# A change to a kernel

A Trainium2 kernel in raw Bass. Each change is traced through the code before it is run; then its result is given, and at the end why.

## The inputs

From the reference program:

~~~python
kernel_name = 'mk_xattn_ffn_d2_seqx_r8_fd53e4'
~~~

The reference program's inputs, by name, type and shape:

~~~text
x: float32 [4, 256, 256]
ctx_1024: float32 [4, 256, 128]
fside_BxSx2_0: float32 [4, 256, 2]
L0_xattn_in_proj_w: float32 [256, 128]
L0_xattn_conv_w: float32 [256, 1, 4]
L0_xattn_conv_b: float32 [256]
L0_xattn_x_proj_w: float32 [40, 256]
L0_xattn_dt_proj_w: float32 [256, 8]
L0_xattn_dt_proj_b: float32 [256]
L0_xattn_A_log: float32 [256, 16]
L0_xattn_D: float32 [256]
L0_ffn_w_gate: float32 [8, 256]
L0_ffn_w1: float32 [8, 704, 256]
L0_ffn_w2: float32 [8, 256, 704]
L0_ffn_w3: float32 [8, 704, 256]
L1_xattn_Wq: float32 [256, 256]
L1_xattn_Wkv: float32 [128, 512]
L1_xattn_Wout: float32 [256, 256]
L1_xattn_bout: float32 [256]
L1_ffn_ln_w: float32 [256]
L1_ffn_ln_b: float32 [256]
L1_ffn_W1: float32 [1024, 256]
L1_ffn_b1: float32 [1024]
L1_ffn_W2: float32 [256, 1024]
L1_ffn_b2: float32 [256]
~~~

## The kernel

This version passes the check below. Parts that the changes do not touch are left out, as marked.

~~~python
from contextlib import ExitStack
from functools import partial
import numpy as np
import concourse.bass as bass
from concourse import mybir
P = 128
B, L, H = 4, 256, 256
T = B * L
NT = T // P
CTX = 128
DI, NST, DTR, TAPS = 256, 16, 8, 4
ND = DI // P
PADL = L + TAPS - 1
E, I = 8, 704
IC = I // 2
KI = (I + P - 1) // P
SLOT_TILES = (2 * T + E * (P - 1)) // P
NHEAD, HD = 32, 8
HPU = 4
UNITS = B * NHEAD // HPU
HS = 32
F = 4 * H
BLK = 32
LUTN = 129
WSCALE = 256.0
SPLIT = 704
# ... lines 27 to 32 stand in the diff
I32, U32 = mybir.dt.int32, mybir.dt.uint32
ALU = mybir.AluOpType
ACT = mybir.ActivationFunctionType
AX = mybir.AxisListType
LOG1P = ((1.0093576, 1.1060659), (-0.08225361, 3.257479), (-1.4247395, 2.7021122), (-2.3216915, 0.43240824))
# ... lines 38 to 46 left out
CON, CON_N = _columns(("ident", P), ("lut", LUTN), ("lut_key", LUTN), ("expert_order", NT * E),
                      ("tile_index", SLOT_TILES + 1), ("ones", E), ("freq", NT * 8), ("rope_sign", NT * 8))
# ... lines 49 to 52 left out
def need(eng, sem, value):
    if not isinstance(value, int) or value > 0:
        eng.wait_ge(sem, value)
# ... lines 56 to 74 left out
def rounds_of(eng, count, late, step, turn, peel):
    loops = (count - peel) // turn
    for r in range(peel):
        step(r, r % turn)
    if loops:
        with eng.Fori(0, loops) as v:
            for j in range(turn):
                step(v * turn + (peel + j), (peel + j) % turn)
    for r in range(peel + loops * turn, count + late):
        step(r, r % turn)
def place_of(i):
# ... lines 86 to 91 stand in the diff
            if 0 <= r - late < count:
# ... lines 93 to 100 stand in the diff
        def sem(name):
            return ctx.enter_context(nc.semaphore(name))
        ps = ctx.enter_context(nc.psum_tensor("ps", [P, 8, 512], F32))
        xa = sb("resid", [P, NT, H])
        zrow = sb("zeros", [P, H])
        xn = sb("normed", [P, NT, H])
        ctxt = sb("ctx_t", [P, T])
        mixp = sb("mix_params", [P, MIX_N])
        dtp = sb("dt_proj", [P, DI])
        routep = sb("route_params", [P, ROUTE_N])
        cons = sb("constants", [P, CON_N])
        cons16 = sb("constants16", [P, 3 * P], F16)
        identb = sb("ident_b", [P, P], BF16)
        w1q = sb("w1_quant_t", [P, 2, F], BF16)
        w2q = sb("w2_quant_t", [P, F // P, H], BF16)
        stats = sb("stats", [P, NT, 6])
        mv = sb("mean_var", [P, NT, 2])
# ... lines 118 to 124 stand in the diff
        ang2 = sb("angles_reduced", [P, 2 * NT * 8])
        sin8 = sb("signed_sin", [P, NT * 8])
        rope_s = sb("rope_scratch", [P, H])
# ... lines 128 to 134 stand in the diff
        chunks_h = weights[:, 0:E * W13E].bitcast(F16).rearrange("p (i n two) -> p i n two", n=SPLIT, two=2)
        NSPLIT = E * W13E // SPLIT
        w2s = weights[:, E * W13E:].rearrange("p (e j n) -> p e j n", e=E, j=KI)
        class Carve:
            def __init__(self, base, at=0):
                self.base, self.at = base, at
            def __call__(self, n, dt=F32):
                words = n if dt in (F32, I32, U32) else (n + 1) // 2
# ... lines 143 to 146 left out
        def col(table, tensor, name, a=0, b=None):
            lo, hi = table[name]
            return tensor[:, lo + a:(hi if b is None else lo + b)]
        ident = col(CON, cons, "ident")
# ... lines 151 to 154 left out
        bcst = c(T, BF16)
        u = c(ND * T).rearrange("p (d t) -> p d t", d=ND)
        dts = c(ND * T).rearrange("p (d t) -> p d t", d=ND)
        dtu = c(ND * T).rearrange("p (d t) -> p d t", d=ND)
        decay = [c(T) for _ in range(4)]
        state = [c(T) for _ in range(4)]
        mixed_y = [c(T) for _ in range(ND)]
        acoef = c(ND * NST)
        c = Carve(work)
        crow = [c(T) for _ in range(2)]
        dtl = c(T)
        c2 = Carve(weights, EARLY * W13E + 16 * P)
        c2.at = EARLY * W13E + 16 * P + T // 2 + 3 * ND * T
        xpad = c2(ND * B * PADL).rearrange("p (d b l) -> p d b l", d=ND, b=B)
        conv = c2(ND * T).rearrange("p (d t) -> p d t", d=ND)
        c3 = Carve(weights, EARLY * W13E + 16 * P + T // 2 + 3 * ND * T)
        sp_abs, sp_exp, sp_relu, *sp_squares = (c3(ND * T).rearrange("p (d t) -> p d t", d=ND) for _ in range(5))
        sp_squares += [sp_abs, Carve(work, 4 * T)(ND * T).rearrange("p (d t) -> p d t", d=ND)]
        c3b = Carve(work, 3 * T)
        rem = c3b(T)
        in_x, in_mix, in_misc, in_con, in_late, in_ffnw, out_done = map(
# ... lines 176 to 188 stand in the diff
            sem, ("xproj_mm", "bc_top", "dtl_copied", "dt_mm", "sp_parts", "bc_split", "dt_ready", "a_ready"))
        b_mm, c_mm, c_copied, decay_done, drive_done, scan_done, prod_done, y_mm = map(
            sem, ("b_mm", "c_mm", "c_copied", "decay_done", "drive_done", "scan_done", "prod_done", "y_mm"))
        gate_done, gated, yt_mm, mixed = map(sem, ("gate_done", "gated", "yt_mm", "mixed"))
        xnt_mm, xnt_copied, logit_mm, picked, rank_mm = map(
            sem, ("xnt_mm", "xnt_copied", "logit_mm", "picked", "rank_mm"))
        wt_mm, wt_copied, wquant = map(sem, ("wt_mm", "wt_copied", "wquant"))
        row_in = [sem(f"row_in{i}") for i in range(HELD)]
        row_out = [sem(f"row_out{i}") for i in range(2)]
        row_mm, rowt_copied, up_mm, silu_done, h_done, ht_mm, ht_copied, down_mm, down_copied = map(
# ... lines 199 to 222 stand in the diff
        c = Carve(work)
        rt = [c(NT * E) for _ in range(12)]
        rt_lut = c(NT * LUTN)
        mask16 = c(NT * E, F16)
        small = [c(NT) for _ in range(6)]
        cum = c(4 * E)
        texp = c((SLOT_TILES + 1) * E)
        xnt_at = c.at
        xnt = c(2 * T).rearrange("p (k t) -> p k t", k=2)
        c = Carve(work, xnt_at)
        table = cons[:, CON["lut"][0]:CON["lut"][0] + H]
        xg = [c(2 * H, F16)] + [a.bitcast(F16) for a in (rope_s[:], zrow[:], table)]
        xgt = [c(4 * P, F16) for _ in range(2)]
        silu_h = [c(I) for _ in range(2)]
        hbuf = [c(KI * P) for _ in range(2)]
# ... lines 238 to 250 stand in the diff
        c = Carve(work)
        ht = [c(KI * P).rearrange("p (j s) -> p j s", j=KI) for _ in range(2)]
        yrow = [c(H) for _ in range(2)]
        assert c.at <= xnt_at
        rounded = [Carve(work, 4 * T + 64 + b * SPLIT // 2)(SPLIT, F16) for b in range(5)]
        rounded_late = Carve(mixp)(SPLIT, F16)
# ... lines 257 to 260 left out
        assert PER * SPLIT == W13E
        PIECES = [("scale", 0), ("round", 0)]
        for i in range(1, NSCAN):
            PIECES += [("scale", i), ("round", i), ("place", i - 1)]
        PIECES.append(("place", NSCAN - 1))
# ... lines 266 to 272 stand in the diff
        kst = c(UNITS * 2 * P, F16).rearrange("p (u t r) -> p u t r", u=UNITS, t=2)
        vst = c(UNITS * 2 * P).rearrange("p (u t r) -> p u t r", u=UNITS, t=2)
        rope_b = c(NT * H)
        orec = [c(4 * 2 * HPU) for _ in range(2)]
        rope_at = c.at
        rope_a = c(NT * H)
        xnt3 = c(2 * T).rearrange("p (k t) -> p k t", k=2)
# ... lines 280 to 284 left out
        c = Carve(work)
        TURN = 6
        qkt = [c(6 * P, F16) for _ in range(TURN)]
# ... lines 288 to 296 left out
        hqt = c(2 * T, BF16).rearrange("p (k t) -> p k t", k=2)
# ... lines 298 to 308 left out
        bank16 = [ps[:, b, :].bitcast(F16) for b in range(8)]
# ... lines 310 to 315 left out
        QUANT_FROM = 12
        VB, KB = (6, 7, 0, 3), (1, 2, 4, 5)
        QD = 2
        def of_units(st, t):
            return st.rearrange("p (b g) t (j r) -> p b g t j r", b=B, r=HS)[:, t // 2, :, t % 2]
        @block.sync
        def _(sp):
            sp.dma_start(ctxt[:], ctx_t).then_inc(in_mix, 16)
            sp.dma_start(mixp[:], mix).then_inc(in_mix, 16)
            sp.dma_start(dtp[96:96 + DTR, :], dt_proj).then_inc(in_mix, 16)
            sp.dma_start(xa[:], x.rearrange("(t p) h -> p t h", p=P)).then_inc(in_x, 16)
            sp.dma_start(sel, bc_select).then_inc(in_misc, 16)
            sp.dma_start(cons[:], con).then_inc(in_con, 16)
            sp.dma_start(cons16[:], con16).then_inc(in_con, 16)
            sp.dma_start(identb[:], ident_b).then_inc(in_con, 16)
            sp.dma_start(routep[:], route).then_inc(in_con, 16)
            if upto >= 2:
                def load_w13(e, loaded=in_w13):
                    sp.dma_start(w13s[:, e].rearrange("p m k n -> p (m k n)"), w13[e]).then_inc(loaded, 16)
                def load_w2(e):
                    sp.dma_start(w2s[:, e].rearrange("p j n -> p (j n)"), w2[e]).then_inc(in_w2, 16)
                for e in range(EARLY):
                    load_w13(e)
# ... lines 339 to 345 stand in the diff
                    load_w13(e, in_w13_late)
                store_normed(0)
                load_w2(0)
                store_normed(1)
                for e in range(1, E - 4):
                    load_w2(e)
                sp.wait_ge(row_in[0], 16)
# ... lines 353 to 371 stand in the diff
                sp.wait_ge(out_done, 16)
            else:
                for t in range(NT):
                    if t < LAST:
                        sp.wait_ge(f2_done, t + 1)
                    else:
                        sp.wait_ge(f2_last, t - LAST + 1)
                    sp.dma_start(out[t * P:(t + 1) * P, :], xa[:, t, :]).then_inc(out_done, 16)
                sp.wait_ge(out_done, 16 * NT)
        @block.gpsimd
        def _(pool):
# ... lines 383 to 390 left out
            def low_w(k):
                for i in range(NSCAN):
                    if ROUND_AT[i] == k:
                        pool.wait_ge(w_hi, i + 1)
                        nc.gpsimd.tensor_tensor(chunks_h[:, i, :, 1], chunks[:, i, :], rounded[i % 5], ALU.subtract) \
# ... lines 396 to 400 left out
            def split_piece(i):
# ... lines 402 to 404 left out
                nc.gpsimd.tensor_tensor(chunks_h[:, i, :, 1], chunks[:, i, :], rounded_late, ALU.subtract)                   .then_inc(w_lo, 1)
# ... lines 406 to 408 left out
            def gather_rows(i):
                if i >= HELD:
                    pool.wait_ge(row_mm, held_until(i))
                if place_of(i) == 3:
                    pool.wait_ge(gates_done, 1)
                pool.indirect_dma_start(
# ... lines 415 to 421 stand in the diff
            for i in range(NSCAN, NSPLIT):
                split_piece(i)
                if i - NSCAN < HELD - 3:
                    gather_rows(4 + i - NSCAN)
            for i in range(HELD + 1, HELD + TURNED):
                gather_rows(i)
            steps = [0]
            def rope_link(ins):
# ... lines 430 to 435 stand in the diff
            for t in range(NT):
                k = xn[:, t, :].rearrange("p (h r) -> p h r", r=HD)
                a = mixp[:, 0:H].rearrange("p (h r) -> p h r", r=HD)
# ... lines 439 to 464 stand in the diff
            pool.wait_ge(stack_zero, 2)
            def stack_q(t):
                pool.wait_ge(q_raw, (t - QD) // 2 + 1)
                q = rope_a[:, t * H:(t + 1) * H].rearrange("p (h r) -> p h r", r=HD)
                a = rope_s[:].rearrange("p (h r) -> p h r", r=HD)
                b = rope_b[:, t * H:(t + 1) * H].rearrange("p (h r) -> p h r", r=HD)
                cs = ang[:, 64 + t * 8:72 + t * 8].unsqueeze(1).broadcast_to([P, NHEAD, HD])
                sn = sin8[:, t * 8:t * 8 + 8].unsqueeze(1).broadcast_to([P, NHEAD, HD])
# ... lines 473 to 478 left out
                dst = of_units(qst, t)
                q = rope_a[:, t * H:(t + 1) * H].rearrange("p (g j r) -> p g j r", g=8, r=HD)
                nc.gpsimd.tensor_copy(dst[:, :, :, 0:8], q).then_inc(pq_step, 1)
                nc.gpsimd.tensor_copy(dst[:, :, :, 16:24], q).then_inc(pq_step, 1)
                pool.wait_ge(pq_step, 6 * (t - QD) + 6)
                nc.gpsimd.tensor_tensor(dst[:, :, :, 8:16], q, dst[:, :, :, 0:8], ALU.subtract) \
# ... lines 485 to 489 left out
            def copy_v(n, b):
                need(pool, pv_mm, n - 1)
                nc.gpsimd.tensor_copy(vu[b % 2], vst[:, bass.ds(n, 1)].rearrange("p a t r -> p (a t) r")) \
                  .then_inc(v_unit, 1)
                if isinstance(n, int) and n in (1, 3, 5):
# ... lines 495 to 499 left out
            nc.gpsimd.tensor_tensor(xa[:], xa[:], col(LATE, late_s, "bout").unsqueeze(1).broadcast_to([P, NT, H]),
                                    ALU.add).then_inc(bout_added, 1)
# ... lines 502 to 504 left out
            pool.wait_ge(bout_added, 1)
            bias_chain = [0]
            def bias_link(ins):
                bias_chain[0] += 1
                ins.then_inc(bias_step, 1)
                pool.wait_ge(bias_step, bias_chain[0])
# ... lines 511 to 515 left out
            nc.gpsimd.memset(thirty_second, 1.0 / 32).then_inc(bias_split, 1)
            def finish(t, b):
                pool.wait_ge(f2_rounded, t + 1)
                nc.gpsimd.tensor_tensor(r4[b], f2[b], xb[:, t, :], ALU.add).then_inc(f2_chain, 1)
                pool.wait_ge(f2_chain, t + 1)
                nc.gpsimd.tensor_tensor(xa[:, t, :], xa[:, t, :], r4[b], ALU.add).then_inc(f2_done, 1)
            unrolled(LAST, [(0, lambda t: finish(t, t % 2))])
        @block.tensor
        def _(pe):
# ... lines 525 to 560 left out
            def add_y(k):
# ... lines 562 to 570 left out
                for h in range(2):
                    if k == STEPS - 1:
                        pe.wait_ge(last_prod, h + 1)
# ... lines 574 to 605 left out
            def project_ctx(g, bank, first, done):
# ... lines 607 to 609 left out
                last.then_inc(done, 1)
# ... lines 611 to 648 left out
            pe.wait_ge(k_saved, NT // 2)
            pe.wait_ge(tokens_known, 1)
# ... lines 651 to 654 left out
            def turn_rows(i, b):
                pe.wait_ge(row_in[place_of(i)], 16 if i < HELD else 16 * ((i - HELD) // TURNED + 2))
# ... lines 657 to 660 left out
                last.then_inc(row_mm, 1)
# ... lines 662 to 713 left out
            pe.wait_ge(wquant, QN)
            pe.wait_ge(down_copied, SLOT_TILES)
# ... lines 716 to 733 left out
            pe.wait_ge(stacked, NT + QD)
            pe.wait_ge(q_raw, (NT - QD) // 2)
            pe.wait_ge(stack_ones, 1)
# ... lines 737 to 870 left out
            def turn_half(half):
                pe.wait_ge(hq_ready, half + 1)
# ... lines 873 to 889 left out
            pe.wait_ge(bias_split, 1)
# ... lines 891 to 921 left out
        def _(act):
            A = nc.scalar.activation
            ln_tiles = [0]
            def deviation(first=0, last=NT):
                ln_tiles[0] += last - first
                act.wait_ge(ln_mv, ln_tiles[0])
                A(sd[:, first:last], mv[:, first:last, 1], ACT.Sqrt, bias=eps_t).then_inc(ln_sd, 1)
# ... lines 929 to 935 left out
            for d in range(ND):
                act.wait_ge(conv_done, d + 1)
                A(u[:, d, :], conv[:, d, :], ACT.Silu, bias=col(MIX, mixp, "conv_b", d, d + 1)).then_inc(u_done, 1)
            act.wait_ge(ln_out, NT)
            A(xn[:], xn[:], ACT.Silu).then_inc(gate_done, 1)
# ... lines 941 to 944 left out
            A(acoef, col(MIX, mixp, "a_log"), ACT.Exp).then_inc(act_step, 1)
            act.wait_ge(act_step, 1)
# ... lines 947 to 972 left out
            def split_w(k):
                for (what, i), at in zip(PIECES, PIECE_AT):
# ... lines 975 to 980 left out
                    elif what == "round":
                        act.wait_ge(w_scaled, i + 1)
                        need(act, w_placed, i - 4)
# ... lines 984 to 992 left out
            A(sd[:, 0:1], ident[:, 0:1], ACT.Sqrt, bias=eps_t).then_inc(sqrt_ready, 1)
            def copy_normed(dst, bank, seen, steps=range(4)):
                for i in steps:
                    half, k = i // 2, i % 2
                    act.wait_ge(xnt_mm, seen + i + 1)
                    A(dst[:, k, half * 512:(half + 1) * 512], ps[:, bank + 2 * k + half, :], ACT.Copy) \
# ... lines 999 to 1006 left out
            act.wait_ge(sqrt_ready, 1)
            for half in range(2):
                deviation(half * NT // 2, (half + 1) * NT // 2)
            def round_rows(half):
                tiles = slice(half * NT // 2, (half + 1) * NT // 2)
                act.wait_ge(ln_out, NT + (half + 1) * NT // 2)
                A(xh[:, tiles, 0, :], xn[:, tiles, :], ACT.Copy).then_inc(hi_rows, 1)
            round_rows(0)
# ... lines 1015 to 1021 stand in the diff
            for g in range(NT // 2):
                act.wait_ge(k_mm, g + 1)
                A(xn[:, 2 * g:2 * g + 2, :], ps[:, KB[g], :], ACT.Copy).then_inc(k_saved, 1)
            def copy_rows(i, b):
                act.wait_ge(row_mm, i + 1)
                need(act, up_mm, 2 * i - 2)
                A(xgt[b], bank16[6][:, 0:4 * P], ACT.Copy).then_inc(rowt_copied, 1)
            def silus(i, b):
                act.wait_ge(up_mm, 2 * i + 1)
                need(act, h_done, i - 1)
                A(silu_h[b].rearrange("p (h n) -> p h n", h=2), ps[:, 0:2, 0:IC], ACT.Silu,
                  scale=1.0 / WSCALE).then_inc(silu_done, 1)
            def copy_ht(i, b):
                act.wait_ge(ht_mm, 2 * i + 1)
                need(act, down_mm, i - 1)
# ... lines 1037 to 1039 left out
            skewed(act, SLOT_TILES, [(2, copy_ht), (0, copy_rows), (1, silus)])
            if upto < 3:
                return
            def cast_tile(st, src, second, t):
                dst = of_units(st, t)
                src = src.rearrange("p (g j r) -> p g j r", g=8, r=HD)
                A(dst[:, :, :, 0:8], src, ACT.Copy).then_inc(cast_hi, 1)
                A(dst[:, :, :, second:second + 8], src, ACT.Copy).then_inc(cast_hi, 1)
            act.wait_ge(down_mm, SLOT_TILES)
            A(vst.rearrange("p u t r -> p (u t) r"), ident.unsqueeze(1).broadcast_to([P, 2 * UNITS, P]), ACT.Copy,
              scale=0.0).then_inc(vst_zero, 1)
            act.wait_ge(stack_ones, 1)
            act.wait_ge(k_roped, NT)
            for t in range(NT):
                cast_tile(kst, xn[:, t, :], 8, t)
            def stack_v(g):
                act.wait_ge(v_mm, g + 1)
                for t in range(2):
                    A(of_units(vst, 2 * g + t)[:, :, :, 0:HD],
                      ps[:, g, t * H:(t + 1) * H].rearrange("p (g j r) -> p g j r", g=8, r=HD),
# ... lines 1060 to 1091 left out
            def exps(n, b, heads):
                need(act, pv_mm, n - 1)
                for j in heads:
                    act.wait_ge(s_mm, HPU * n + (j + 1))
                    A(pexp[b % 2][:, 2 * j * L:2 * (j + 1) * L], ps[:, 4 + j % 2, :], ACT.Exp,
                      scale=float(1.0 / np.sqrt(HD))).then_inc(exp_done, 1)
# ... lines 1098 to 1128 left out
            def round_f(t, b):
                act.wait_ge(f1_mm, t + 1)
                need(act, gelu_done, t - 1)
                A(f1[b], ps[:, 2 * b:2 * b + 2, :], ACT.Copy).then_inc(f_rounded, 1)
            def gelus(t, b):
                act.wait_ge(f_rounded, t + 1)
# ... lines 1135 to 1143 left out
            def round_f2(t, b):
                act.wait_ge(f2_mm, t + 1)
                need(act, f2_done, t - 1)
                A(f2[b], ps[:, 6 + b, 0:H], ACT.Copy).then_inc(f2_rounded, 1)
# ... lines 1148 to 1151 left out
        def _(dve):
            v = nc.vector
            chain = [0]
            def link(ins):
                chain[0] += 1
                ins.then_inc(ln_chain, 1)
                dve.wait_ge(ln_chain, chain[0])
# ... lines 1159 to 1181 left out
            def ln_apply_affine(src, between, dst, weight, bias, tiles):
                ln_scale(tiles)
                for t in tiles:
                    outs[0] += 1
                    v.scalar_tensor_tensor(out=between[:, t, :], in0=src[:, t, :], scalar=mv[:, t, 0:1],
                                           in1=weight, op0=ALU.subtract, op1=ALU.mult).then_inc(ln_out, 1)
# ... lines 1188 to 1225 left out
            v.tensor_tensor(bcst[0:32, :], rem[0:32, :], bcst[0:32, :], ALU.subtract).then_inc(bc_split, 1)
# ... lines 1227 to 1247 left out
            def gate_first(k):
                if k == NST + 1:
                    dve.wait_ge(gate_done, 1)
                    dve.wait_ge(y_mm, NST)
                    v.tensor_tensor(mixed_y[0].rearrange("p (b l) -> p b l", b=B),
                                    ps[:, 6:8, :].rearrange("p a (b l) -> p (a b) l", b=2),
                                    xn[:].rearrange("p (b e) l -> p b e l", e=ND)[:, :, 0, :], ALU.mult) \
# ... lines 1255 to 1258 left out
            for h in range(2):
                st = state[(STEPS - 1) % 4][:, h * 512:(h + 1) * 512]
                v.tensor_tensor(st, st, ps[:, 4 + h, :], ALU.mult).then_inc(last_prod, 1)
            for h in range(2):
                dve.wait_ge(y_mm, STEPS + h)
                v.tensor_tensor(mixed_y[1][:, h * 512:(h + 1) * 512].rearrange("p (b l) -> p b l", b=2),
                                ps[:, 6 + h, :].rearrange("p (b l) -> p b l", b=2),
                                xn[:].rearrange("p (b e) l -> p b e l", e=ND)[:, 2 * h:2 * h + 2, 1, :], ALU.mult) \
                    .then_inc(gated, 1)
            def add_mixed(b):
                dve.wait_ge(yt_mm, b + 1)
                v.tensor_tensor(xa[:, 2 * b:2 * b + 2, :].rearrange("p a h -> p (a h)"),
                                xa[:, 2 * b:2 * b + 2, :].rearrange("p a h -> p (a h)"), ps[:, b, :], ALU.add) \
                    .then_inc(mixed, 1)
            for half in range(2):
                for b in range(2 * half, 2 * half + 2):
                    add_mixed(b)
                for b in range(2 * half, 2 * half + 2):
                    dve.wait_ge(mixed, b + 1)
                    for t in range(2 * b, 2 * b + 2):
                        ln_sums(xa, t)
# ... lines 1280 to 1282 left out
            for half in range(2):
                ln_apply(xa, xn, range(half * NT // 2, (half + 1) * NT // 2), back=1 - half)
            def rest_of_rows(half):
                tiles = slice(half * NT // 2, (half + 1) * NT // 2)
                dve.wait_ge(hi_rows, half + 1)
                v.tensor_tensor(xh[:, tiles, 1, :], xn[:, tiles, :], xh[:, tiles, 0, :], ALU.subtract) \
                    .then_inc(low_rows, 1)
            rest_of_rows(0)
# ... lines 1291 to 1300 stand in the diff
                link(v.tensor_reduce(am, amax_in, AX.X, ALU.max, apply_absolute_value=True))
                link(v.tensor_scalar(am, am, 2.0 ** -100, None, ALU.max))
                link(v.tensor_scalar(e2.bitcast(I32), am.bitcast(I32), 0x7F800000, None, ALU.bitwise_and))
                link(v.tensor_scalar(inv.bitcast(I32), e2.bitcast(I32), -1.0, float(0x7F000000 + (6 << 23)),
                                     ALU.mult, ALU.add))
                link(v.tensor_scalar(sc, e2, 1.0 / 64, None, ALU.mult))
            def mx_quant(dst, src, y, scr, nb):
# ... lines 1308 to 1312 left out
                link(v.tensor_scalar(y, y, MAGIC, -MAGIC, ALU.add, ALU.add))
                return v.scalar_tensor_tensor(out=blocks(dst), in0=blocks(y), scalar=127.0,
                                              in1=sc.unsqueeze(2).broadcast_to([P, nb, BLK]), op0=ALU.min,
                                              op1=ALU.mult)
            def quant_weights(m, step):
# ... lines 1318 to 1323 stand in the diff
                elif step == 1:
                    link(v.tensor_tensor(raw, raw, inv.unsqueeze(2).broadcast_to([P, 64, BLK]), ALU.mult))
                elif step == 2:
                    link(v.tensor_scalar(fw_raw, fw_raw, MAGIC, -MAGIC, ALU.add, ALU.add))
                else:
                    v.scalar_tensor_tensor(out=dst, in0=raw, scalar=127.0,
                                           in1=sc.unsqueeze(2).broadcast_to([P, 64, BLK]), op0=ALU.min,
                                           op1=ALU.mult).then_inc(wquant, 1)
# ... lines 1332 to 1341 left out
            link(v.tensor_tensor(v3(sh), v3(li), over(m_), ALU.subtract))
            link(v.tensor_scalar(sh, sh, -128.0, None, ALU.max))
            link(v.scalar_tensor_tensor(out=key, in0=sh, scalar=float(E), in1=col(CON, cons, "expert_order"),
# ... lines 1345 to 1357 left out
            link(v.tensor_tensor_scan(upto_, col(CON, cons, "ones"), tiles, 0.0, ALU.mult, ALU.add))
            link(v.tensor_tensor(before, upto_, tiles, ALU.subtract))
            link(v.scalar_tensor_tensor(out=v3(pe_), in0=before.unsqueeze(1).broadcast_to([P, NT, E]),
                                        scalar=float(P), in1=v3(ps[:, 3, 0:NT * E]), op0=ALU.mult, op1=ALU.add))
            pairs = work[:, 4 * NT * E:6 * NT * E]
            at_slot = work[:, 8 * NT * E:10 * NT * E]
            link(v.tensor_tensor(at_slot.rearrange("p (s n) -> p s n", s=2), pairs.rearrange("p (s n) -> p s n", s=2),
                                 pe_.unsqueeze(1).broadcast_to([P, 2, NT * E]), ALU.mult))
            link(v.tensor_reduce(slot, at_slot.rearrange("p (s e) -> p s e", e=E), AX.X, ALU.add))
            link(v.tensor_scalar(slot_tile, slot, 0.5 - P / 2, 1.0 / P, ALU.add, ALU.mult))
            link(v.tensor_scalar(slot_tile, slot_tile, MAGIC, 1.0 - MAGIC, ALU.add, ALU.add))
            link(v.scalar_tensor_tensor(out=slot_row, in0=slot_tile, scalar=-float(P), in1=slot, op0=ALU.mult,
                                        op1=ALU.add))
            def by_tile(a):
                return a.unsqueeze(2).broadcast_to([P, 2 * NT, SLOT_TILES])
            link(v.tensor_tensor(in_tile, col(CON, cons, "tile_index", 1).unsqueeze(1)
                                 .broadcast_to([P, 2 * NT, SLOT_TILES]), by_tile(slot_tile), ALU.is_equal))
            v.tensor_tensor(in_tile, in_tile, by_tile(token_id), ALU.mult).then_inc(one_hot, 1)
            for n in range(2):
                q = slice(n * NT, (n + 1) * NT)
# ... lines 1378 to 1386 stand in the diff
            link(v.tensor_tensor(tx, col(CON, cons, "tile_index").unsqueeze(2).broadcast_to([P, SLOT_TILES + 1, E]),
                                 upto_.unsqueeze(1).broadcast_to([P, SLOT_TILES + 1, E]), ALU.is_ge))
            te = rt_lut[:, 0:SLOT_TILES + 1]
            link(v.tensor_reduce(te, tx, AX.X, ALU.add))
            v.tensor_scalar(tile_expert[:], te, float(E - 1), None, ALU.min).then_inc(experts_known, 1)
            dve.wait_ge(experts_known, 1)
            lt = rt_lut.rearrange("p (t n) -> p t n", t=NT)
            link(v.tensor_tensor(lt, col(CON, cons, "lut_key").unsqueeze(1).broadcast_to([P, NT, LUTN]),
                                 k2_.unsqueeze(2).broadcast_to([P, NT, LUTN]), ALU.is_equal))
            link(v.tensor_tensor(lt, lt, col(CON, cons, "lut").unsqueeze(1).broadcast_to([P, NT, LUTN]), ALU.mult))
# ... lines 1397 to 1399 left out
            link(v.tensor_scalar(gate_w[:, 0, :], rec_, 65536.0, None, ALU.mult))
            link(v.tensor_tensor(gate_w[:, 1, :], rec_, ev, ALU.mult))
            dve.wait_ge(sin_done, 1)
            v.tensor_tensor(sin8[:], ang[:, 0:64], col(CON, cons, "rope_sign"), ALU.mult).then_inc(sin_signed, 1)
            dve.wait_ge(sin_signed, 1)
            v.memset(ev, 0.0).then_inc(gates_done, 1)
            def gate_h(i, b):
                dve.wait_ge(up_mm, 2 * i + 2)
                dve.wait_ge(silu_done, i + 1)
                need(dve, ht_mm, 2 * i - 2)
                v.tensor_tensor(hbuf[b][:, 0:I].rearrange("p (h n) -> p h n", h=2),
                                silu_h[b].rearrange("p (h n) -> p h n", h=2), ps[:, 2:4, 0:IC], ALU.mult) \
# ... lines 1412 to 1418 stand in the diff
                    if 0 <= i - QUANT_FROM - 5 * m < 4:
                        quant_weights(m, i - QUANT_FROM - 5 * m)
            skewed(dve, SLOT_TILES, [(1, gate_h), (1, quants), (2, copy_down)], peel=SLOT_TILES)
            if upto >= 3:
                dve.wait_ge(down_mm, SLOT_TILES)
                link(v.memset(kst.rearrange("p u t r -> p (u t r)").bitcast(U32), 0))
                v.memset(kst.rearrange("p u t (j r) -> p (u t j) r", r=HS)[:, :, 24:25], -1.0).then_inc(stack_ones, 1)
            def low_halves(st, src, t, seen, low):
                dst = of_units(st, t)
                dve.wait_ge(cast_hi, seen)
# ... lines 1429 to 1441 stand in the diff
                        ln_moments(range(NT // 2))
                    if t == NT // 2:
                        dve.wait_ge(stacked, NT // 2)
                        ln_apply(xa, xn, range(NT // 2))
# ... lines 1446 to 1448 left out
            dve.wait_ge(stacked, NT)
            ln_apply(xa, xn, range(NT // 2, NT))
            for t in range(QD + 1):
                if t < QD:
                    dve.wait_ge(q_mm, t // 2 + 1)
                    src = ps[:, 4 + t // 2, (t % 2) * H:(t % 2 + 1) * H].rearrange("p (h r) -> p h r", r=HD)
                    a = rope_a[:, t * H:(t + 1) * H].rearrange("p (h r) -> p h r", r=HD)
                    b = rope_b[:, t * H:(t + 1) * H].rearrange("p (h r) -> p h r", r=HD)
                    cs = ang[:, 64 + t * 8:72 + t * 8].unsqueeze(1).broadcast_to([P, NHEAD, HD])
                    sn = sin8[:, t * 8:t * 8 + 8].unsqueeze(1).broadcast_to([P, NHEAD, HD])
# ... lines 1459 to 1462 left out
                if t:
                    low_halves(qst, rope_a[:, (t - 1) * H:t * H], t - 1, 2 * NT + 2 * t, 8)
            def maxima(n, b, half):
                dve.wait_ge(mx_mm, 2 * n + (half + 1))
                rows = qst[:, bass.ds(n, 1)].rearrange("p a t (j r) -> p j (a t) r", r=HS)
                v.tensor_reduce(rows[:, 2 * half:2 * half + 2, :, 24],
                                ps[:, 2 * half:2 * half + 2, :].rearrange("p j (t k) -> p j t k", t=2),
                                AX.X, ALU.max).then_inc(mx_done, 1)
            def copy_o(n, b):
                dve.wait_ge(pv_mm, n + 1)
                v.tensor_copy(ost[:, bass.ds(n, 1), :].rearrange("p a q -> p (a q)"), ps[:, 7, 0:L]) \
# ... lines 1474 to 1476 left out
            def norm_o(g, k):
# ... lines 1478 to 1480 left out
                for t in range(2):
                    v.reciprocal(r[:, :, t, :], o[:, :, t, :, HD]).then_inc(o_rec, 1)
                for t in range(2):
                    dve.wait_ge(o_rec, 2 * (2 * g + k) + t + 1)
# ... lines 1485 to 1491 left out
            dve.wait_ge(bout_added, 1)
# ... lines 1493 to 1505 left out
            for half in range(2):
# ... lines 1507 to 1524 left out
                mx_quant(hqb[:, cols], hb[:, cols], hn.bitcast(BF16)[:, cols], [q[:, blks] for q in qs],
                         NT // 2 * H // BLK).then_inc(hq_ready, 1)
# ... lines 1527 to 1547 left out
            for t in range(LAST, NT):
                dve.wait_ge(f2_rounded, t + 1)
                link(v.tensor_tensor(r4[t % 2], f2[t % 2], xb[:, t, :], ALU.add))
                v.tensor_tensor(xa[:, t, :], xa[:, t, :], r4[t % 2], ALU.add).then_inc(f2_last, 1)
def kernel(x, ctx_1024, fside_BxSx2_0, L0_xattn_in_proj_w, L0_xattn_conv_w, L0_xattn_conv_b, L0_xattn_x_proj_w,
# ... lines 1553 to 1558 left out
    def rows(a, n):
# ... lines 1560 to 1575 left out
    before = np.triu(np.ones((P, P)), 1)
# ... lines 1577 to 1612 left out
~~~

## The check

Each version is built for the chip and then run in the instruction-level simulator with its race detector on. The run must end, and the outputs must be finite and agree with the reference within bounds. A version can fail by a data race, a semaphore race, a deadlock, NaN or inf, wrong values, a read of memory that it has not written, or a refusal by the build. The simulator fills memory that was never written with NaN and refuses most reads of bytes that still belong to an earlier tile.

## Change 1, to the kernel above

~~~diff
--- before.py
+++ after.py
@@ -27,6 +27,7 @@
 SCANNED = 3
 EPS = 1e-5
 HELD = 12
+EARLY_TILES = 9
 TURNED = 3
 MAGIC = 12582912.0
 F32, BF16, F16 = mybir.dt.float32, mybir.dt.bfloat16, mybir.dt.float16
@@ -86,6 +87,8 @@
     return i if i < HELD else i % TURNED
 def held_until(i):
     return i - HELD + 1 if i < HELD + TURNED else i - TURNED + 1
+def sent_by(i, b):
+    return sum(1 for n in range(EARLY_TILES, i) if n % 2 == b)
 def unrolled(count, stages):
     for r in range(count + max(late for late, _ in stages)):
         for late, stage in stages:
@@ -93,8 +96,9 @@
                 stage(r - late)
 def build(nc, x, ctx_t, mix, dt_proj, route, w13, w2, late, ffn_w1, ffn_w2, con, con16, bc_select, ident_b, out,
           upto=4):
-    rows16 = nc.dram_tensor("normed_rows", (T, 2 * H), F16, kind="Internal").ap()
-    expert_out = nc.dram_tensor("expert_rows", (SLOT_TILES * P, H), F32, kind="Internal").ap()
+    rows16 = nc.dram_tensor("normed_rows", (1 + T, 2 * H), F16, kind="Internal").ap()
+    expert_out = nc.dram_tensor("expert_rows", (1 + 2 * T, H), F32, kind="Internal").ap()
+    early_rows = nc.dram_tensor("early_rows", (EARLY_TILES * P, H), F32, kind="Internal").ap()
     with ExitStack() as ctx:
         def sb(name, shape, dt=F32):
             return ctx.enter_context(nc.sbuf_tensor(name, shape, dt))
@@ -118,7 +122,7 @@
         sd = sb("deviation", [P, NT])
         rs = sb("inv_deviation", [P, NT])
         gate_w = sb("gate_weights", [P, 2, NT])
-        slots_i = sb("slots", [P, 2, NT], I32)
+        dest_of = sb("dest_of_slot", [P, SLOT_TILES], I32)
         token_of = sb("token_of_slot", [P, SLOT_TILES], I32)
         tile_expert = sb("tile_expert", [P, SLOT_TILES + 1], I32)
         ang = sb("angles", [P, 2 * NT * 8])
@@ -128,7 +132,7 @@
         W13E = 2 * 2 * I
         W2E = KI * H
         weights = sb("weights", [P, E * (W13E + W2E)])
-        work = sb("work", [P, 8000])
+        work = sb("work", [P, 7992])
         w13s = weights[:, 0:E * W13E].rearrange("p (e m k n) -> p e m k n", e=E, m=2, k=2)
         w13h = weights[:, 0:E * W13E].bitcast(F16).rearrange("p (e m k n two) -> p e m k n two", e=E, m=2, k=2, two=2)
         chunks = weights[:, 0:E * W13E].rearrange("p (i n) -> p i n", n=SPLIT)
@@ -176,13 +180,13 @@
             sem, ("in_x", "in_mix", "in_misc", "in_con", "in_late", "in_ffnw", "out_done"))
         in_w13, in_w13_late, in_w2, w_scaled, w_hi, w_lo, w_placed = map(
             sem, ("in_w13", "in_w13_late", "in_w2", "w_scaled", "w_hi", "w_lo", "w_placed"))
-        last_prod, gates_done, sqrt_ready, silu_ready = map(
-            sem, ("last_prod", "gates_done", "sqrt_ready", "silu_ready"))
+        last_prod, gates_done, sqrt_ready = map(
+            sem, ("last_prod", "gates_done", "sqrt_ready"))
         hi_rows, low_rows, rows_stored, one_hot, token_mm, tokens_known, experts_known = map(
             sem, ("hi_rows", "low_rows", "rows_stored", "one_hot", "token_mm", "tokens_known", "experts_known"))
         in_ffn2 = sem("in_ffn2")
         ln_stats, ln_mv, ln_sd, ln_out, ln_chain = map(sem, ("ln_stats", "ln_mv", "ln_sd", "ln_out", "ln_chain"))
-        dve_step, act_step = sem("dve_step"), sem("act_step")
+        act_step = sem("act_step")
         zero_pad, proj_mm, proj_copied, conv_done, u_done = map(
             sem, ("zero_pad", "proj_mm", "proj_copied", "conv_done", "u_done"))
         xproj_mm, bc_top, dtl_copied, dt_mm, sp_parts, bc_split, dt_ready, a_ready = map(
@@ -199,24 +203,27 @@
             sem, ("row_mm", "rowt_copied", "up_mm", "silu_done", "h_done", "ht_mm", "ht_copied", "down_mm",
                   "down_copied"))
         gathered = [sem(f"gathered{i}") for i in range(4)]
+        row_sent = [sem(f"row_sent{i}") for i in range(2)]
+        old_in = [sem(f"old_in{i}") for i in range(2)]
+        old_out = [sem(f"old_out{i}") for i in range(2)]
         combined = sem("combined")
         stack_zero, v_copied, roped, cast_hi, stacked, q_mm, rope_tab, sin_done = map(
             sem, ("stack_zero", "v_copied", "roped", "cast_hi", "stacked", "q_mm", "rope_tab", "sin_done"))
-        k_mm, v_mm, k_saved, v_saved, k_roped, rope_step, sin_signed, stack_ones = map(
-            sem, ("k_mm", "v_mm", "k_saved", "v_saved", "k_roped", "rope_step", "sin_signed", "stack_ones"))
+        k_mm, v_mm, k_saved, k_roped, rope_step, sin_signed, stack_ones = map(
+            sem, ("k_mm", "v_mm", "k_saved", "k_roped", "rope_step", "sin_signed", "stack_ones"))
         q_raw, pq_step, stacked_late, vst_zero = map(sem, ("q_raw", "pq_step", "stacked_late", "vst_zero"))
         y_saved, skip_ready, pad_zero = sem("y_saved"), sem("skip_ready"), sem("pad_zero")
         gelu_read, f2_last = sem("gelu_read"), sem("f2_last")
         sp_exped, sp_squared = sem("sp_exped"), sem("sp_squared")
-        bout_added, bias_step, bias_split, f_rounded, fy_done, f2_rounded = map(
-            sem, ("bout_added", "bias_step", "bias_split", "f_rounded", "fy_done", "f2_rounded"))
+        bout_added, bias_step, bias_split, f_rounded, f2_rounded = map(
+            sem, ("bout_added", "bias_step", "bias_split", "f_rounded", "f2_rounded"))
         t1_mm, t1_copied, mx_mm, mx_done, s_mm, exp_done, v_unit = map(
             sem, ("t1_mm", "t1_copied", "mx_mm", "mx_done", "s_mm", "exp_done",
                   "v_unit"))
         pv_mm, o_copied, ot_mm, o_norm, at_mm, at_copied, wo_mm, attn_done = map(
             sem, ("pv_mm", "o_copied", "ot_mm", "o_norm", "at_mm", "at_copied", "wo_mm", "attn_done"))
-        o_rec, fq_chain, f2_chain, hq_ready = map(
-            sem, ("o_rec", "fq_chain", "f2_chain", "hq_ready"))
+        o_rec, f2_chain, hq_ready = map(
+            sem, ("o_rec", "f2_chain", "hq_ready"))
         hq_mm, hq_copied, f1_mm, gelu_done, fq_done, ft_mm, ft_copied, f2_mm, f2_done = map(
             sem, ("hq_mm", "hq_copied", "f1_mm", "gelu_done", "fq_done", "ft_mm", "ft_copied", "f2_mm",
                   "f2_done"))
@@ -238,13 +245,15 @@
         xh = Carve(work, c.at)(NT * 2 * H, F16).rearrange("p (t two h) -> p t two h", t=NT, two=2)
         xg += [Carve(work, c.at + n * H)(2 * H, F16) for n in range(8)]
         fw_raw = c(2 * F)
+        old = w2q[:].rearrange("p a b -> p (a b)").bitcast(F32).rearrange("p (n h) -> p n h", n=4)
         c = Carve(work, xnt_at + 2 * T)
         key16 = c(P, F16)
         token_id = c(2 * NT)
         slot, slot_tile, slot_row = (c(2 * NT) for _ in range(3))
         in_tile = c(2 * NT * SLOT_TILES, F16).rearrange("p (s i) -> p s i", s=2 * NT)
         in_row = c(2 * NT * P, F16).rearrange("p (s r) -> p s r", s=2 * NT)
-        lane = c(1)
+        lane, lane_far = c(1), c(1)
+        far = c(SLOT_TILES)
         assert c.at <= xnt_at + H + 4 * P + 2 * I + 2 * KI * P
         c = Carve(dtp)
         fw_scr = [c(64) for _ in range(4)]
@@ -266,7 +275,7 @@
         PIECE_AT = [3 + p * 28 // len(PIECES) for p in range(len(PIECES))]
         ROUND_AT = {i: PIECE_AT[p] for p, (what, i) in enumerate(PIECES) if what == "round"}
         c = Carve(weights)
-        gat = [[c(H) for _ in range(2)] for _ in range(4)]
+        gat = [c(2 * H).rearrange("p (s h) -> p s h", s=2) for _ in range(4)]
         late_s = c(LATE_N)
         late_end = c.at
         qst = c(UNITS * 2 * P, F16).rearrange("p (u t r) -> p u t r", u=UNITS, t=2)
@@ -339,7 +348,9 @@
                 def store_normed(half):
                     sp.wait_ge(low_rows, half + 1)
                     tiles = slice(half * NT // 2, (half + 1) * NT // 2)
-                    sp.dma_start(rows16[half * T // 2:(half + 1) * T // 2, :].rearrange("(t p) w -> p t w", p=P),
+                    if half == 0:
+                        sp.dma_start(rows16[0:1, :], xh[0:1, 0].rearrange("p two h -> p (two h)")).then_inc(rows_stored, 16)
+                    sp.dma_start(rows16[1 + half * T // 2:1 + (half + 1) * T // 2, :].rearrange("(t p) w -> p t w", p=P),
                                  xh[:, tiles].rearrange("p t two h -> p t (two h)")).then_inc(rows_stored, 16)
                 sp.wait_ge(yt_mm, B)
                 for e in range(EARLY, E):
@@ -353,19 +364,35 @@
                 for e in range(E - 4, E):
                     load_w2(e)
                 def store_rows(i, b):
-                    if i == HELD - 3:
-                        sp.wait_ge(row_mm, HELD)
-                        sp.dma_start(fw_raw, ffn_w1).then_inc(in_ffnw, 16)
-                    if i == QUANT_FROM + 2:
-                        sp.wait_ge(wquant, 1)
-                        sp.dma_start(fw_raw, ffn_w2).then_inc(in_ffn2, 16)
                     sp.wait_ge(down_copied, i + 1)
-                    sp.dma_start(expert_out[i * P:(i + 1) * P, :], yrow[b]).then_inc(row_out[b], 16)
-                for i in range(SLOT_TILES):
+                    sp.dma_start(early_rows[i * P:(i + 1) * P, :], yrow[b]).then_inc(row_out[b], 16)
+                def reload_rows(j):
+                    sp.wait_ge(row_out[j % 2], 16 * (j // 2 + 1))
+                    need(sp, old_out[j % 2], 16 * (j // 2))
+                    sp.dma_start(old[:, j % 2, :], early_rows[j * P:(j + 1) * P, :]).then_inc(old_in[j % 2], 16)
+                for i in range(EARLY_TILES):
                     store_rows(i, i % 2)
+                for j in range(2):
+                    reload_rows(j)
+                sp.wait_ge(row_mm, HELD)
+                sp.dma_start(fw_raw, ffn_w1).then_inc(in_ffnw, 16)
+                for j in range(2, 6):
+                    reload_rows(j)
+                sp.wait_ge(wquant, 1)
+                sp.dma_start(fw_raw, ffn_w2).then_inc(in_ffn2, 16)
+                for j in range(6, EARLY_TILES):
+                    reload_rows(j)
             if upto >= 3:
                 sp.wait_ge(down_mm, SLOT_TILES)
                 sp.dma_start(late_s, late).then_inc(in_late, 16)
+                for b in range(2):
+                    sp.wait_ge(row_sent[b], 16 * sent_by(SLOT_TILES, b))
+                for j in range(2):
+                    sp.wait_ge(old_out[j], 16 * ((EARLY_TILES + 1 - j) // 2))
+                for t in range(NT):
+                    need(sp, combined, t - 3)
+                    sp.dma_start(gat[t % 4], expert_out[1:, :].rearrange("(s t p) h -> p t s h", s=2, p=P)[:, t]) \
+                        .then_inc(gathered[t % 4], 16)
             if upto < 4:
                 sp.wait_ge([None, mixed, combined, attn_done][upto], [None, B, NT, NT][upto])
                 sp.dma_start(out.rearrange("(t p) h -> p t h", p=P), xa[:]).then_inc(out_done, 16)
@@ -415,7 +442,7 @@
                     xg[place_of(i)], None, rows16,
                     bass.IndirectOffsetOnAxis(ap=token_of[:, i:i + 1].bitcast(U32), axis=0)) \
                     .then_inc(row_in[place_of(i)], 16)
-            pool.wait_ge(rows_stored, 32)
+            pool.wait_ge(rows_stored, 48)
             pool.wait_ge(tokens_known, 1)
             for i in range(4):
                 gather_rows(i)
@@ -430,6 +457,20 @@
                 steps[0] += 1
                 ins.then_inc(rope_step, 1)
                 pool.wait_ge(rope_step, steps[0])
+            last_sent = []
+            def scatter_rows(i, rows, done):
+                for sent in last_sent[-1:]:
+                    pool.wait_ge(sent, 16 * sum(1 for other in last_sent if other is sent))
+                last_sent.append(done)
+                pool.indirect_dma_start(
+                    expert_out, bass.IndirectOffsetOnAxis(ap=dest_of[:, i:i + 1].bitcast(U32), axis=0), rows, None) \
+                    .then_inc(done, 16)
+            def scatter_fresh(i):
+                pool.wait_ge(down_copied, i + 1)
+                scatter_rows(i, yrow[i % 2], row_sent[i % 2])
+            def scatter_old(j):
+                pool.wait_ge(old_in[j % 2], 16 * (j // 2 + 1))
+                scatter_rows(j, old[:, j % 2, :], old_out[j % 2])
             pool.wait_ge(k_saved, NT // 2)
             pool.wait_ge(sin_signed, 1)
             pool.wait_ge(row_mm, 4)
@@ -439,26 +480,30 @@
                 b = table.rearrange("p (h r) -> p h r", r=HD)
                 cs = ang[:, 64 + t * 8:72 + t * 8].unsqueeze(1).broadcast_to([P, NHEAD, HD])
                 sn = sin8[:, t * 8:t * 8 + 8].unsqueeze(1).broadcast_to([P, NHEAD, HD])
+                gather_rows(HELD + TURNED + t)
+                scatter_fresh(EARLY_TILES + t)
                 rope_link(nc.gpsimd.tensor_tensor(a, k, cs, ALU.mult))
                 rope_link(nc.gpsimd.tensor_tensor(b[:, :, 0::2], k[:, :, 1::2], sn[:, :, 0::2], ALU.mult))
                 rope_link(nc.gpsimd.tensor_tensor(b[:, :, 1::2], k[:, :, 0::2], sn[:, :, 1::2], ALU.mult))
                 ins = nc.gpsimd.tensor_tensor(k, a, b, ALU.add)
                 ins.then_inc(k_roped, 1)
                 pool.wait_ge(k_roped, t + 1)
-                gather_rows(HELD + TURNED + t)
-            for b in range(2):
-                pool.wait_ge(row_out[b], 16 * ((SLOT_TILES + 1 - b) // 2))
+                scatter_old(t)
+            scatter_fresh(EARLY_TILES + NT)
+            for j in range(NT, EARLY_TILES):
+                scatter_old(j)
+            for i in range(EARLY_TILES + NT + 1, SLOT_TILES):
+                scatter_fresh(i)
             pool.wait_ge(down_mm, SLOT_TILES)
-            for t in range(NT):
-                need(pool, combined, t - 3)
-                for s in range(2):
-                    pool.indirect_dma_start(
-                        gat[t % 4][s], None, expert_out,
-                        bass.IndirectOffsetOnAxis(ap=slots_i[:, s, t:t + 1].bitcast(U32), axis=0),
-                        ).then_inc(gathered[t % 4], 16)
             if upto < 3:
                 return
             nc.gpsimd.memset(qst.rearrange("p u t r -> p (u t r)").bitcast(U32), 0).then_inc(stack_zero, 1)
+            pool.wait_ge(stack_ones, 1)
+            for t in range(NT):
+                dst = of_units(kst, t)
+                pool.wait_ge(cast_hi, 2 * t + 2)
+                nc.gpsimd.tensor_tensor(dst[:, :, :, 16:24], xn[:, t, :].rearrange("p (g j r) -> p g j r", g=8, r=HD),
+                                        dst[:, :, :, 0:8], ALU.subtract).then_inc(stacked, 1)
             pool.wait_ge(vst_zero, 1)
             nc.gpsimd.memset(vst.rearrange("p u t (j r) -> p (u t j) r", r=HS)[:, :, 8:9], 1.0) \
               .then_inc(stack_zero, 1)
@@ -1015,7 +1060,7 @@
             copy_normed(xnt, 4, 0)
             round_rows(1)
             act.wait_ge(sqrt_ready, 1)
-            A(sd[:, 0:1], ident[:, 0:1], ACT.Silu).then_inc(silu_ready, 1)
+            A(sd[:, 0:1], ident[:, 0:1], ACT.Silu)
             for e in range(EARLY, E):
                 scale_expert(e)
             act.wait_ge(low_rows, 2)
@@ -1291,10 +1336,11 @@
             dve.wait_ge(w_placed, NSCAN)
             v.tensor_copy(key16, col(CON, cons, "lut_key", 0, P))
             link(v.tensor_reduce(lane, before16, AX.X, ALU.add))
-            link(v.tensor_scalar(lane, lane, -1.0, P - 1.0, ALU.mult, ALU.add))
+            link(v.tensor_scalar(lane, lane, -1.0, float(P), ALU.mult, ALU.add))
+            link(v.tensor_scalar(lane_far, lane, float(T), None, ALU.add))
             for n in range(2):
-                v.tensor_scalar(token_id[:, n * NT:(n + 1) * NT], col(CON, cons, "tile_index", 0, NT), float(P), lane,
-                                ALU.mult, ALU.add)
+                v.tensor_scalar(token_id[:, n * NT:(n + 1) * NT], col(CON, cons, "tile_index", 0, NT), float(P),
+                                (lane, lane_far)[n], ALU.mult, ALU.add)
             rest_of_rows(1)
             def mx_scales(scr, amax_in):
                 am, e2, inv, sc = scr
@@ -1318,6 +1364,9 @@
                 dst = (w1q, w2q)[m].rearrange("p a b -> p (a b)").rearrange("p (n k) -> p n k", k=BLK)
                 raw = fw_raw.rearrange("p (n k) -> p n k", k=BLK)
                 _, _, inv, sc = fw_scr
+                if m == 1 and step == 3:
+                    for j in range(2):
+                        dve.wait_ge(old_out[j], 16 * ((EARLY_TILES + 1 - j) // 2))
                 if step == 0:
                     dve.wait_ge((in_ffnw, in_ffn2)[m], 16)
                     mx_scales(fw_scr, raw)
@@ -1378,9 +1427,10 @@
                 v.tensor_tensor(in_row[:, q, :], key16.unsqueeze(1).broadcast_to([P, NT, P]),
                                 slot_row[:, q].unsqueeze(2).broadcast_to([P, NT, P]), ALU.is_equal) \
                     .then_inc(one_hot, 1)
-            v.tensor_copy(slots_i.rearrange("p s t -> p (s t)"), slot)
             dve.wait_ge(token_mm, 1)
-            v.tensor_copy(token_of[:], ps[:, 7, 0:SLOT_TILES]).then_inc(tokens_known, 1)
+            link(v.tensor_scalar(far, ps[:, 7, 0:SLOT_TILES], T + 0.5, float(T), ALU.is_gt, ALU.mult))
+            v.tensor_tensor(token_of[:], ps[:, 7, 0:SLOT_TILES], far, ALU.subtract).then_inc(tokens_known, 1)
+            v.tensor_copy(dest_of[:], ps[:, 7, 0:SLOT_TILES])
             for b in range(2):
                 v.memset(hbuf[b][:, I:KI * P], 0.0).then_inc(pad_zero, 1)
             tx = texp.rearrange("p (i e) -> p i e", e=E)
@@ -1412,7 +1462,10 @@
                     .then_inc(h_done, 1)
             def copy_down(i, b):
                 dve.wait_ge(down_mm, i + 1)
-                need(dve, row_out[b], (i // 2) * 16 if isinstance(i, int) else (i - b) * 8)
+                if i - 2 < EARLY_TILES:
+                    need(dve, row_out[b], (i // 2) * 16)
+                else:
+                    dve.wait_ge(row_sent[b], 16 * sent_by(i - 1, b))
                 v.tensor_scalar(yrow[b], ps[:, 7, 0:H], 1.0 / WSCALE, None, ALU.mult).then_inc(down_copied, 1)
             def quants(i, b):
                 for m in range(QN):
@@ -1429,13 +1482,12 @@
                 v.tensor_tensor(dst[:, :, :, low:low + 8], src.rearrange("p (g j r) -> p g j r", g=8, r=HD),
                                 dst[:, :, :, 0:8], ALU.subtract).then_inc(stacked, 1)
             for t in range(NT):
-                dve.wait_ge(gathered[t % 4], 32 * (t // 4 + 1))
-                link(v.scalar_tensor_tensor(out=xa[:, t, :], in0=gat[t % 4][0], scalar=gate_w[:, 0, t:t + 1],
+                dve.wait_ge(gathered[t % 4], 16 * (t // 4 + 1))
+                link(v.scalar_tensor_tensor(out=xa[:, t, :], in0=gat[t % 4][:, 0, :], scalar=gate_w[:, 0, t:t + 1],
                                             in1=xa[:, t, :], op0=ALU.mult, op1=ALU.add))
-                v.scalar_tensor_tensor(out=xa[:, t, :], in0=gat[t % 4][1], scalar=gate_w[:, 1, t:t + 1],
+                v.scalar_tensor_tensor(out=xa[:, t, :], in0=gat[t % 4][:, 1, :], scalar=gate_w[:, 1, t:t + 1],
                                        in1=xa[:, t, :], op0=ALU.mult, op1=ALU.add).then_inc(combined, 1)
                 if upto >= 3:
-                    low_halves(kst, xn[:, t, :], t, 2 * t + 2, 16)
                     dve.wait_ge(combined, t + 1)
                     ln_sums(xa, t)
                     if t == NT // 2 - 1:
~~~

### Trace

1. Hunks in order.
- `EARLY_TILES = 9`; `sent_by(i, b)` counts tiles 9..i-1 of parity b.
- DRAM: `rows16` has 1+T rows, `expert_out` 1+2T rows; `early_rows` is new.
- SBUF: `slots_i` becomes `dest_of` [P, 23]; `work` shrinks to 7992 words.
- Semaphores: `silu_ready`, `dve_step`, `v_saved`, `fy_done`, `fq_chain` go; `row_sent`, `old_in`, `old_out` (two each) come.
- `old` views `w2q` as fp32; `lane_far` and `far` are carved; `gat` is one [P, 2, H] block per slot.
- SP: a dummy row 0 is stored, 9 early tiles are stored and reloaded, and plain combine loads replace gathers.
- Pool: `rows_stored` wait 48, scatters of fresh and old tiles, gathers moved earlier, the `kst` low halves.
- ACT: the Silu warm-up loses its increment.
- DVE: ids from 1 to 2T, `far`, `token_of`, `dest_of`, waits in `quant_weights` and `copy_down`, 16-count `gathered`, no `low_halves(kst, ...)`.

2. Constants. T=1024, NT=8, SLOT_TILES=(2048+1016)//128=23. `sent_by(23, b)`: 9..21 odd is 7, 10..22 even is 7.

3. Are the ids exact and in range? `lane` was P-1-sum and is now P-sum, so one larger. First choices give 1..1024; with `lane_far` second choices give 1025..2048. `in_tile` is F16, and F16 holds integers through 2048 exactly. An empty slot sums to 0. `far` is T where the value exceeds 1024.5, so `token_of` is 0..1024 and fits 1+T rows. `dest_of` is 0..2048 and fits 1+2T rows. `lane`, `lane_far` and `far` all go through `link`, which waits. The `token_of` operation has one PSUM input and one SBUF input, which is legal. Closed.

4. Do the new carvings collide? From `xnt_at`: 2048+64+16+48+184+1024+2+23=3409 words, under the asserted 256+512+1408+1536=3712. From `xnt_at` aside, `far` at 3386..3409 lies in `hbuf[1]`, whose pad begins at 2944+704=3648; the first data write is `gate_h`, later on the same engine and past its linked waits such as `experts_known`. `xnt_at` is 2104, so `fw_raw` ends at 2104+3712+2048=7864, under 7992. The tables grow by 7 words and `work` gives back 8. The attention carving is left out.

5. `v.tensor_copy(dest_of[:], ps[:, 7, 0:SLOT_TILES])` has no increment and follows the one on `tokens_known`. Can Pool read `dest_of` too soon? The first scatter is tile 9 and waits `down_copied` >= 10, raised by DVE work far behind it, past linked waits such as `experts_known`. The Trainium skill's PSUM page gives VectorE a strict FIFO queue. Can PE overwrite bank 7 under the copy? The down matmul needs `h_done`, raised by `gate_h` after the copy. PE lines right after `pe.wait_ge(tokens_known, 1)` are left out; the row transposes land in bank 6. No fault shown.

6. Rows: `store_normed(0)` issues two DMAs and `store_normed(1)` one, so 48 is the full total and no partial count is trusted. Every `rows16` row is written before a gather, row 0 included.

7. Duplicate destinations: padding slots all scatter to row 0. The Trainium skill's DMA page warns that a repeated index in one scatter keeps only one writer. The combine reads `expert_out[1:, :]`, so row 0 is never read. Rows 1..2048 each get one slot. Across scatters, `scatter_rows` waits for the full count of the preceding one, so two never overlap. The finding is harmless to values.

8. Buffer reuse of `yrow`. `copy_down(10)`: i-2=8<9, so `row_out[0]` >= 80, five even stores (0,2,4,6,8), correct. `copy_down(9)`: 64, four odd stores. `copy_down(11)`: `sent_by(10, 1)`=1, so 16, tile 9's scatter. `copy_down(22)`: n in 9..20 even is 6, the last being tile 20. All match.

9. `old` slots. `reload_rows(0)` waits `row_out[0]` >= 16; `reload_rows(2)` waits `old_out[0]` >= 16; `reload_rows(8)` waits 64, the scatters of 0,2,4,6. `scatter_old(j)` waits 16*(j//2+1). One DMA is in flight per semaphore. The only printed competing writer of `w2q` at this stage is the m=1 step 3 quantisation, which waits 80 and 64, all nine scatters. Earlier uses in left-out lines cannot be judged.

10. Deadlock over the new waits? DVE round r runs `gate_h(r-1)`, `quants(r-1)`, `copy_down(r-2)`.
- `in_ffnw` is needed at round 13; SP needs `down_copied` 9 and `row_mm` 12. DVE has done `copy_down(10)`. Closed.
- `copy_down(11)` in round 13 needs scatter 9, behind `gather_rows(15)`, which needs `row_mm` 13: row tile 12, gathered before the rope loop.
- For i = 11 to 18 `copy_down(i)` needs `row_mm` i+2, tile i+1's transpose, which precedes that tile's up matmul; `gate_h(i+1)` comes before `copy_down(i)` on DVE, so it is already owed.
- `in_ffn2` at round 18 needs reloads through 5, hence `scatter_old(3)`, at Pool t=3: `row_mm` 16 and `down_copied` 13. DVE has 16 copies. Closed.

11. The tightest points come later. `scatter_old(6)` needs reload 6, behind `sp.wait_ge(wquant, 1)`, raised at i=15, round 16. Before it DVE needs `copy_down(13)`, hence scatter 11 at Pool t=2. That needs only old scatters 0 and 1. Closed. The m=1 step 3 wait comes at i=20, round 21, and needs `scatter_old(8)`, behind `scatter_fresh(17)`, which needs `down_copied` 18. `copy_down(18)` ran in round 20, so 19 copies exist. `copy_down(18)` itself needs scatter 16 at t=7, behind old 6, which is free by then. Closed.

12. Combine. SP waits `row_sent` 112 on both parities and `old_out` 80 and 64, so all 23 scatters have landed. The view `(s t p)` after row 0 puts token t*128+p, choice s, at 1+s*1024+t*128+p, equal to `dest_of`. Load t waits `combined` >= t-3, so slot t%4 is free; DVE waits 16*(t//4+1). `gat` overlays expert 0's weights, and `sp.wait_ge(down_mm, SLOT_TILES)` precedes it. Closed.

13. `kst` on Pool. `stack_ones` orders the memsets; `cast_hi` >= 2t+2 covers both of ACT's casts of tile t; Pool writes columns 16:24 as `low_halves(..., 16)` did. Operands are SBUF only, legal for GpSimd. ACT's casts need `k_roped`, already raised, and `stack_ones`, raised after `down_mm`, so no cycle. Could mixed increments meet a `stacked` wait early? DVE adds its own only after `dve.wait_ge(stacked, NT)`; PE waits for NT+QD. DVE overwrites `xn` tiles 0..3 only after `stacked` 4, raised by the Pool reads. Closed.

14. Moved gathers: `gather_rows(15+t)` goes to places 0..2, while rope uses `table`, place 3, and `mixp`. No overlap. The removed Pool `row_out` wait is replaced by step 12's waits.

15. Weighing: the riskiest access is the reuse of `w2q` as `old`, closed by the `old_out` waits before m=1 step 3. Next is the uncounted `dest_of` copy, closed by `down_copied`. Remaining risk lies in left-out lines and the duplicate row-0 writes. No printed line yields a failure, so the forecast is a pass.

Verdict before the run: it passes the check (chance of passing: 82 in 100).

### Result

The version passed the check. It also gave the right result on a Trainium2 chip.

## Why change 1 passed

A near version failed with a data race:

~~~text
RaceCondition: Single-core race (core 0)
WRITE(expert_rows) without proper synchronization with prior op WRITE(expert_rows) that updates row_sent0 to 32, but this WRITE only waited on row_sent0 >= 16. Both are SDMA packets (numbered per (queue, engine) ring, over the whole run, in the order their producers registered them): prior is packets on SWDGE queue 0 (qPoolDynamic) engines 8,9,10,11,12,13,14,15 (#25 on engine 0); current is packets on SWDGE queue 0 (qPoolDynamic) engines 8,9,10,11,12,13,14,15 (#26 on engine 0): the two DMAs spray these bytes over their engines differently (or the simulator does not know which engine moves whic [cut]
[cut]
~~~

From that version to this one:

~~~diff
--- before.py
+++ after.py
@@ -458,5 +458,9 @@
                 ins.then_inc(rope_step, 1)
                 pool.wait_ge(rope_step, steps[0])
+            last_sent = []
             def scatter_rows(i, rows, done):
+                for sent in last_sent[-1:]:
+                    pool.wait_ge(sent, 16 * sum(1 for other in last_sent if other is sent))
+                last_sent.append(done)
                 pool.indirect_dma_start(
                     expert_out, bass.IndirectOffsetOnAxis(ap=dest_of[:, i:i + 1].bitcast(U32), axis=0), rows, None) \
@@ -479,5 +483,4 @@
                 gather_rows(HELD + TURNED + t)
                 scatter_fresh(EARLY_TILES + t)
-                scatter_old(t)
                 rope_link(nc.gpsimd.tensor_tensor(a, k, cs, ALU.mult))
                 rope_link(nc.gpsimd.tensor_tensor(b[:, :, 0::2], k[:, :, 1::2], sn[:, :, 0::2], ALU.mult))
@@ -486,7 +489,9 @@
                 ins.then_inc(k_roped, 1)
                 pool.wait_ge(k_roped, t + 1)
+                scatter_old(t)
+            scatter_fresh(EARLY_TILES + NT)
             for j in range(NT, EARLY_TILES):
                 scatter_old(j)
-            for i in range(EARLY_TILES + NT, SLOT_TILES):
+            for i in range(EARLY_TILES + NT + 1, SLOT_TILES):
                 scatter_fresh(i)
             pool.wait_ge(down_mm, SLOT_TILES)
~~~

The easiest place to break is `expert_out` row 0. Padding slots hold id 0 in `dest_of`, so one scatter after another can write that row, and all run on one Pool queue. The deciding rule is on the skill's DMA page: two DMAs through the same engine or queue are not ordered, and only the full completion count orders them.

This version keeps it: `scatter_rows` waits `16 * sum(1 for other in last_sent if other is sent)` on the preceding scatter's semaphore before issuing.

The near version lacked that wait. Its message reports two writes of `expert_rows`, the prior one raising `row_sent0` to 32. By the code that is tile 12's scatter, since even fresh tiles start at 10. The current write had waited only for `row_sent0 >= 16`, which it knew indirectly: `copy_down(12)` waits 16*`sent_by(11, 0)` = 16 and `scatter_fresh(12)` waits for that copy. The current write is likely `scatter_old(3)`, issued right after. With `last_sent`, it waits for 32 first.

Which bytes collided is not stated; row 0 is the row the code shares. The combine reads `expert_out[1:, :]`, so row 0's content never reaches a result; no chip run of the near version is shown. The moved calls alone would not order the writes.

The trace in hindsight. The forecast was right. Step 7 decided it: "`scatter_rows` waits for the full count of the preceding one, so two never overlap", together with row 0 never being read. The other steps cover ids to 2048, 3409 of 3712 words, `fw_raw` ending at 7864, 48 for `rows_stored`, 112 on each `row_sent`, 80 and 64 on `old_out`, and rounds 13, 16, 18 and 21. Step 15 ranks the `w2q` reuse as riskiest; the near run shows a fault at the scatter order instead. Steps 4, 5 and 9 leave the attention carving, the PE lines after `tokens_known` and earlier uses of `w2q` to unprinted lines; the simulator pass shows no fault reported there. Step 15's doubt about duplicate row-0 writes is settled by the passing check.

To carry over. When gathers at the reader become indirect scatters with a shared dummy row, check that each scatter waits for the full completion count of the previous one, even on one queue, and that nothing reads the dummy row.
